# A change to a kernel

A Trainium2 kernel in raw Bass. Each change is traced through the code before it is run; then its result is given, and at the end why.

## The inputs

From the reference program:

~~~python
kernel_name = 'mk_prb_d1_jaxref_r8_7a434a'
_drawn_inputs = setup_inputs
def setup_inputs(seed: int=0):
    np.random.seed(seed)
    _w = jnp.asarray
    def _L0_attn_setup():
        import jax, jax.numpy as jnp
        import numpy as np
        B, N, D = (8, 128, 512)
        H = 8
        HEAD_DIM = D // H
        E = HEAD_DIM // H
        key = jax.random.key(seed)
        ks = jax.random.split(key, 7)
        s = 0.02
        return {'x': jax.random.normal(ks[0], (B, N, D), dtype=jnp.float32), 'Wqk_w': jax.random.normal(ks[1], (2 * HEAD_DIM, D), dtype=jnp.float32) * s, 'Wqk_b': jnp.zeros((2 * HEAD_DIM,), dtype=jnp.float32), 'Wv_w': jax.random.normal(ks[2], (HEAD_DIM, D), dtype=jnp.float32) * s, 'Wv_b': jnp.zeros((HEAD_DIM,), dtype=jnp.float32), 'Wo_w': jax.random.normal(ks[3], (D, HEAD_DIM), dtype=jnp.float32) * s, 'Wo_b': jnp.zeros((D,), dtype=jnp.float32)}
    _L0_attn_in = _L0_attn_setup()
    def _L0_ffn_setup():
        import jax, jax.numpy as jnp
        import numpy as np
        TOP_K = 2
        key = jax.random.key(seed)
        k0, k1, k2 = jax.random.split(key, 3)
        B, S, D, H, E = (4, 256, 512, 512, 8)
        sc = 1.0 / np.sqrt(D).astype(np.float32)
        x = jax.random.normal(k0, (B, S, D), dtype=jnp.float32)
        W_gate = jax.random.normal(k1, (D, E), dtype=jnp.float32) * sc
        b_gate = jnp.zeros((E,), dtype=jnp.float32)
        W_e = jax.random.normal(k2, (E, D, H), dtype=jnp.float32) * sc
        b_e = jnp.zeros((E, H), dtype=jnp.float32)
        return {'x': x, 'W_gate': W_gate, 'b_gate': b_gate, 'W_e': W_e, 'b_e': b_e}
    _L0_ffn_in = _L0_ffn_setup()
    _d = {'L0_attn_x': _L0_attn_in['x'], 'L0_attn_Wqk_w': _L0_attn_in['Wqk_w'], 'L0_attn_Wqk_b': _L0_attn_in['Wqk_b'], 'L0_attn_Wv_w': _L0_attn_in['Wv_w'], 'L0_attn_Wv_b': _L0_attn_in['Wv_b'], 'L0_attn_Wo_w': _L0_attn_in['Wo_w'], 'L0_attn_Wo_b': _L0_attn_in['Wo_b'], 'L0_ffn_W_gate': _L0_ffn_in['W_gate'], 'L0_ffn_b_gate': _L0_ffn_in['b_gate'], 'L0_ffn_W_e': _L0_ffn_in['W_e'], 'L0_ffn_b_e': _L0_ffn_in['b_e']}
    _x0 = _d['L0_attn_x']
    _d['L0_attn_x'] = jax.random.normal(jax.random.fold_in(jax.random.key(seed), 1), (4, 512, 512), dtype=_x0.dtype)
    del _x0
    return _d
def setup_inputs(seed=0):
    import zlib
    import numpy as np
    out = dict(_drawn_inputs(seed))
    spreads = {'L0_attn_Wqk_b': (0.0, 0.8),
     'L0_attn_Wv_b': (0.0, 0.8),
     'L0_attn_Wo_b': (0.0, 0.1),
     'L0_ffn_b_gate': (0.0, 0.1),
     'L0_ffn_b_e': (0.0, 0.1)}
    factors = {'L0_attn_Wqk_w': 8.0, 'L0_attn_Wv_w': 8.0, 'L0_attn_Wo_w': 8.0}
    for name, (base, spread) in spreads.items():
        noise = np.random.default_rng([zlib.crc32(name.encode()), seed]).standard_normal(out[name].shape)
        drawn = base * np.exp(spread * noise) if base else spread * noise
        out[name] = jnp.asarray(drawn.astype(out[name].dtype))
    for name, factor in factors.items():
        out[name] = (out[name] * factor).astype(out[name].dtype)
    return out
~~~

## The kernel

This version passes the check below. Parts that the changes do not touch are left out, as marked.

~~~python
from contextlib import ExitStack
import concourse.bass as bass
from concourse import mybir
F32 = mybir.dt.float32
F32R = mybir.dt.float32r
BF16 = mybir.dt.bfloat16
I32 = mybir.dt.int32
U32 = mybir.dt.uint32
ALU = mybir.AluOpType
ACT = mybir.ActivationFunctionType
AX = mybir.AxisListType
P = 128
B, N, D = 4, 512, 512
T = B * N
NT = T // P
KC = D // P
H, HE = 8, 8
HD = H * HE
G = 2
HG = H // G
NE, F = 8, 512
# ... lines 22 to 40 stand in the diff
    x_rows = x.rearrange("b n d -> (b n) d")
    out_rows = out.rearrange("b n d -> (b n) d")
    xn_dram = nc.dram_tensor("xn_rows", (T, D), F32).ap()
    y_dram = nc.dram_tensor("expert_rows", (NS * P, F), F32).ap()
    ctx = ExitStack()
    with ctx:
        def sb(name, shape, dt, where=ctx):
            return where.enter_context(nc.sbuf_tensor(name, shape, dt))
        def sem(name):
            return ctx.enter_context(nc.semaphore(name))
        ident = sb("ident", [P, P], F32)
        before = sb("before", [P, P], BF16)
        ones = sb("ones", [P, P], BF16)
        ramp_i = sb("ramp_i", [P, P], I32)
        ramp = sb("ramp", [P, P], F32)
        part_i = sb("part_i", [P, 1], I32)
        part = sb("part", [P, 1], F32)
        lower = sb("lower", [P, NE, NE], F32)
# ... lines 59 to 62 left out
        proj = sb("proj", [P, NT, PW], F32)
        slots_i = sb("slots_i", [P, 2, NT], I32)
        gather_i = sb("gather_i", [P, NS], I32)
# ... lines 66 to 72 left out
        row_max = sb("row_max", [P, 2, H, QT], F32)
        rows_era = ExitStack()
        row_in = sb("row_in", [P, RI, D], F32, rows_era)
        rows_era.close()
        rout = ExitStack()
        top_f = sb("top_f", [P, NT, 8], F32, rout)
        pick = sb("pick", [P, 2, NT, NE], F32, rout)
        mask = sb("mask", [P, NT + 1, NE], BF16, rout)
        place = sb("place", [P, NT + 1, NE], F32, rout)
        tiles_gt = sb("tiles_gt", [P, NE, NT], F32, rout)
        tri = sb("tri", [P, NE, NE], F32, rout)
        ecol = sb("ecol", [P, 4, NE], F32, rout)
        te_cmp = sb("te_cmp", [P, NS, NE], F32, rout)
        te_f = sb("te_f", [P, NS], F32, rout)
        slot_p = sb("slot_p", [P, 2, NT, NE], F32, rout)
# ... lines 88 to 104 stand in the diff
        wp_lo = sb("wp_lo", [P, KC, PW], F32R, sub)
        gate_w = sb("gate_w", [P, KC, NE], F32, sub)
        bias_p = sb("bias_p", [P, PW], F32, sub)
        sub.close()
        lay_0 = sb("lay_0", [P, QT, G * P], F32)
        k_t0 = sb("k_t0", [P, G, N], F32R)
        q_t0 = sb("q_t0", [P, G, N], F32R)
        era = ExitStack()
        bias_e = sb("bias_e", [P, NE, F], F32, era)
        w_split = sb("w_split", [P, NE, 2, KC, F], F32R, era)
        era.close()
        k_head1 = sb("k_head1", [P, H, N], F32R)
        k_head0 = sb("k_head0", [P, H, N], F32R)
        lay_1 = sb("lay_1", [P, QT, G * P], F32)
        lay_2 = sb("lay_2", [P, QT, G * P], F32)
        k_t1 = sb("k_t1", [P, G, N], F32R)
        q_t1 = sb("q_t1", [P, G, N], F32R)
        k_head2 = sb("k_head2", [P, H, N], F32R)
        lay_3 = sb("lay_3", [P, QT, G * P], F32)
        q_t2 = sb("q_t2", [P, G, N], F32R)
        v_ones = sb("v_ones", [P, NT, H, VC], F32)
# ... lines 126 to 133 left out
        lay = [lay_0, lay_1, lay_2, lay_3]
# ... lines 135 to 137 left out
        ps_s = ctx.enter_context(nc.psum_tensor("ps_s", [P, RS, 512], F32))
        ps_t = ctx.enter_context(nc.psum_tensor("ps_t", [P, 2, 512], F32))
        ps_o = ctx.enter_context(nc.psum_tensor("ps_o", [P, 512], F32))
        ps_m = ctx.enter_context(nc.psum_tensor("ps_m", [P, 2, 512], F32))
# ... lines 142 to 144 left out
        pool_step = sem("pool_step")
        dve_step = sem("dve_step")
# ... lines 147 to 166 left out
        hot_ready = sem("hot_ready")
        hot_used = sem("hot_used")
        tokens_found = sem("tokens_found")
        gather_ready = sem("gather_ready")
        rows_in = [sem(f"rows_in{s}") for s in range(RI)]
        rows_turned = sem("rows_turned")
        rows_hi = sem("rows_hi")
        rows_lo = sem("rows_lo")
        y_made = sem("y_made")
        y_biased = sem("y_biased")
        y_done = sem("y_done")
        y_out = [sem(f"y_out{s}") for s in range(4)]
        heads_zero = [sem(f"heads_zero{s}") for s in range(3)]
# ... lines 180 to 185 stand in the diff
        scores_ready = sem("scores_ready")
        max_done = sem("max_done")
        max_laid = sem("max_laid")
        logits_ready = sem("logits_ready")
        exp_done = sem("exp_done")
# ... lines 191 to 194 left out
        ya_in = [sem(f"ya_in{i}") for i in range(NT)]
        yb_in = [sem(f"yb_in{i}") for i in range(NT)]
        y_relu = sem("y_relu")
        half_bias = sem("half_bias")
# ... lines 199 to 217 stand in the diff
        misc = list(FIRST)
        for n in range(NS):
            misc += tile_jobs(n)
        for b in range(B):
# ... lines 222 to 225 left out
        misc_no = {job: n for n, job in enumerate(misc)}
        def wait_kept(eng, job):
            m = misc_no[job]
            eng.wait_ge(misc_freed[m % 2], m // 2 + 1)
        def wait_filled(eng, job):
            eng.wait_ge(misc_filled, misc_no[job] + 1)
        def score_bank(n):
            if n < H * QT:
                return (ps_s[:, 2, :], ps_o[:])[n % 2]
            return ps_s[:, n % RS, :]
        def unit_scores(b, u):
# ... lines 237 to 242 stand in the diff
            def load_x(i):
                if i >= RI:
                    sp.wait_ge(xn_made, i - RI + 1)
                sp.dma_start(row_in[:, i % RI, :], x_rows[i * P:(i + 1) * P, :]).then_inc(x_in[i % RI], 16)
            load_x(0)
            load_x(1)
            sp.dma_start(row_mid[:, 0, :], wqk).then_inc(weights_in, 16)
            sp.dma_start(row_mid[0:HD, 1, :], wv).then_inc(weights_in, 16)
            wo_src = wo.rearrange("(c p) k -> p c k", p=P)
            wo_dst = row_mid[:, 2, :].rearrange("p (c k) -> p c k", c=KC)
            sp.dma_start(wo_dst[:, :, 0:HD], wo_src).then_inc(weights_in, 16)
            sp.dma_start(wo_dst[:, :, HD:2 * HD], wo_src).then_inc(weights_in, 16)
            sp.dma_start(gate_w[:], wg.rearrange("(c p) e -> p c e", p=P)).then_inc(weights_in, 16)
            def load_w(c):
                if c >= RW:
                    sp.wait_ge(w_lo_made, c - RW + 1)
                e, half = divmod(c, 2)
                src = we[e].rearrange("(c p) h -> p c h", p=P)[:, 2 * half:2 * half + 2, :]
                sp.dma_start(stage[:, c % RW, :, :], src).then_inc(w_in[c % RW], 16)
            for i in range(2, RI):
                load_x(i)
            def row(ap):
                return ap.rearrange("(a d) -> a d", a=1).to_broadcast([P, ap.shape[0]])
            sp.dma_start(bias_p[:, 0:2 * HD], row(bqk)).then_inc(biases_in, 16)
            sp.dma_start(bias_p[:, 2 * HD:3 * HD], row(bv)).then_inc(biases_in, 16)
            sp.dma_start(bias_p[:, 3 * HD:PW], row(bg)).then_inc(biases_in, 16)
            sp.dma_start(bias_o[:], row(bo)).then_inc(biases_in, 16)
            for c in range(RW):
                load_w(c)
            for i in range(NT):
                sp.wait_ge(xn_made, i + 1)
                sp.dma_start(xn_dram[i * P:(i + 1) * P, :], row_mid[:, i % 4, :]).then_inc(xn_out[i % 4], 16)
# ... lines 275 to 278 left out
            sp.wait_ge(projected, NT)
            sp.wait_ge(proj_kept, NT)
            sp.wait_ge(w_lo_made, 2 * NE)
            sp.wait_ge(w_hi_made, 2 * NE)
            sp.dma_start(bias_e[:], be.rearrange("(a e) h -> a e h", a=1).to_broadcast([P, NE, F])).then_inc(bias_e_in, 16)
# ... lines 284 to 290 stand in the diff
                    rows = slice(32 * j, 32 * j + 32)
                    sp.dma_start(k_head[b % 3][rows, g * HG + j, :].bitcast(F32), k_t[b % 2][rows, g, :].bitcast(F32)).then_inc(heads_in[b % 3][g], 16)
# ... lines 293 to 301 stand in the diff
                wait_kept(sp, ("out", i // QT, i % QT))
                sp.dma_start(out_rows[i * P:(i + 1) * P, :], res[:, i % 4, :]).then_inc(res_out[i % 4], 16)
            for g in range(G):
                load_heads(1, g)
            sp.wait_ge(y_made, NS)
            for i in range(QT):
                load_acc(i)
            for g in range(G):
                load_heads(2, g)
            for i in range(QT, NT):
                load_acc(i)
            for g in range(G):
                load_heads(3, g)
            for i in range(NT):
                store(i)
            for s in range(4):
                sp.wait_ge(res_out[s], 16 * NT // 4)
        @block.gpsimd
        def _(pool):
            steps = [0]
            def link(ins):
                steps[0] += 1
                ins.then_inc(pool_step, 1)
                pool.wait_ge(pool_step, steps[0])
            link(pool.memset(ident[:], 0.0))
            pool.affine_select(out=ident[:], in_=ident[:], compare_op=ALU.not_equal, fill=1.0, base=0,
                               pattern=[[-1, P]], channel_multiplier=1).then_inc(consts_ready, 1)
            pool.memset(eps_t[:], EPS).then_inc(consts_ready, 1)
            link(pool.memset(ones[:], 1.0))
            pool.affine_select(out=before[:], in_=ones[:], compare_op=ALU.is_gt, fill=0.0, base=0,
                               pattern=[[1, P]], channel_multiplier=-1).then_inc(consts_ready, 1)
            link(pool.iota(ramp_i[:], pattern=[[1, P]], base=0, channel_multiplier=0))
            pool.tensor_copy(ramp[:], ramp_i[:]).then_inc(consts_ready, 1)
            link(pool.iota(part_i[:], pattern=[[0, 1]], base=0, channel_multiplier=1))
            pool.tensor_copy(part[:], part_i[:]).then_inc(consts_ready, 1)
            link(pool.memset(lower[:], 1.0))
            pool.affine_select(out=lower[:], in_=lower[:], compare_op=ALU.is_gt, fill=0.0, base=0,
                               pattern=[[1, NE], [-1, NE]], channel_multiplier=0).then_inc(consts_ready, 1)
            for c in range(2 * NE):
                e, half = divmod(c, 2)
                pool.wait_ge(w_in[c % RW], 16 * (c // RW + 1))
                pool.wait_ge(w_hi_made, c + 1)
# ... lines 344 to 372 stand in the diff
            pool.wait_ge(gather_ready, 1)
            def gather(n):
                if n >= RI:
                    pool.wait_ge(rows_turned, n - RI + 1)
                pool.indirect_dma_start(row_in[:, n % RI, :], None, xn_dram,
                                        bass.IndirectOffsetOnAxis(ap=gather_i[:, n:n + 1], axis=0)).then_inc(rows_in[n % RI], 16)
# ... lines 379 to 381 left out
            pool.tensor_scalar(bias_o[:], bias_o[:], 0.5, None, ALU.mult).then_inc(half_bias, 1)
            pool.wait_ge(half_bias, 1)
            for n in range(NS):
                pool.wait_ge(y_relu, n + 1)
# ... lines 386 to 416 stand in the diff
                pool.wait_ge(before_it[i], 16)
                pool.indirect_dma_start(acc[:, i, :], None, y_dram,
                                        bass.IndirectOffsetOnAxis(ap=slots_i[:, r, i:i + 1], axis=0),
                                        compute_op=ALU.add).then_inc(landed[i], 16)
            for i in range(NT + 2):
                if i < NT:
# ... lines 423 to 428 stand in the diff
            def split_w(c):
                e, half = divmod(c, 2)
                act.wait_ge(w_in[c % RW], 16 * (c // RW + 1))
                act.activation(w_split[:, e, 0, 2 * half:2 * half + 2, :], stage[:, c % RW, :, :],
# ... lines 433 to 443 left out
            act.activation(wp_hi[:, :, 0:3 * HD], wp_ps, ACT.Copy).then_inc(weights_split, 1)
            act.wait_ge(weights_in, 80)
            act.activation(wp_hi[:, :, 3 * HD:PW], gate_w[:], ACT.Copy).then_inc(weights_split, 1)
            for i in range(NT):
# ... lines 448 to 451 left out
                if i == 1:
                    act.activation(wo_hi[:], ps_s[:, 2, :], ACT.Copy).then_inc(weights_split, 1)
# ... lines 454 to 464 left out
            def rows_high(n):
                act.wait_ge(rows_turned, n + 1)
                if n >= 2:
                    act.wait_ge(y_made, n - 1)
# ... lines 469 to 472 left out
            def keep(kind, b, g):
                m = misc_no[(kind, b, g)]
                act.wait_ge(misc_filled, m + 1)
                if kind == "k":
                    if b >= 2:
                        for part in range(G):
                            act.wait_ge(heads_in[(b - 2) % 3][part], 16 * HG * ((b - 2) // 3 + 1))
# ... lines 480 to 530 left out
        def _(dve):
            steps = [0]
            def link(ins):
                steps[0] += 1
                ins.then_inc(dve_step, 1)
                dve.wait_ge(dve_step, steps[0])
            dve.memset(ps_o[:], 0.0).then_inc(dve_step, 1)
            steps[0] += 1
            def moments(g):
                for i in (2 * g, 2 * g + 1):
                    dve.wait_ge(x_in[i % RI], 16 * (i // RI + 1))
                    dve.bn_stats(stats[:, g % 2, i % 2, :], row_in[:, i % RI, :]).then_inc(dve_step, 1)
                    steps[0] += 1
                for i in (2 * g, 2 * g + 1):
                    dve.wait_ge(dve_step, steps[0] - 1 + i % 2 if i % 2 else steps[0] - 1)
                    dve.bn_aggr(mv[:, i, :], stats[:, g % 2, i % 2, :]).then_inc(dve_step, 1)
                    steps[0] += 1
                dve.wait_ge(dve_step, steps[0])
                ts = slice(2 * g, 2 * g + 2)
                dve.tensor_scalar(small[:, 0, ts], mv[:, ts, 1], EPS, None, ALU.add).then_inc(var_ready, 1)
            def scales(g):
                ts = slice(2 * g, 2 * g + 2)
# ... lines 553 to 560 left out
                dve.scalar_tensor_tensor(out=small[:, 6, ts], in0=mv[:, ts, 0], scalar=-1.0,
                                         in1=small[:, 5, ts], op0=ALU.mult, op1=ALU.mult).then_inc(norm_ready, 1)
            def low(i):
# ... lines 564 to 566 left out
                dve.tensor_tensor(t_lo[:, i % 2, :], ps_t[:, i % 2, :], t_hi[:, i % 2, :].bitcast(F32),
                                  ALU.subtract).then_inc(lo_made, 1)
            def keep_proj(i):
# ... lines 570 to 572 left out
                dve.tensor_tensor(proj[:, i, :], ps_s[:, i % 2, 0:PW], bias_p[:], ALU.add).then_inc(proj_kept, 1)
            def top(i):
# ... lines 575 to 577 left out
                dve.max_index(top_i[:, i, :], top_v[:, i, :], logits).then_inc(dve_step, 1)
# ... lines 579 to 584 left out
            dve.tensor_tensor(wp_lo[:, :, 0:3 * HD], wp_ps, wp_hi[:, :, 0:3 * HD].bitcast(F32), ALU.subtract).then_inc(weights_split, 1)
            dve.tensor_tensor(wp_lo[:, :, 3 * HD:PW], gate_w[:], wp_hi[:, :, 3 * HD:PW].bitcast(F32),
                              ALU.subtract).then_inc(weights_split, 1)
            for i in range(NT):
# ... lines 589 to 591 left out
                if i == 1:
                    dve.wait_ge(weights_split, 5)
                    dve.tensor_tensor(wo_lo[:], ps_s[:, 2, :], wo_hi[:].bitcast(F32), ALU.subtract).then_inc(weights_split, 1)
# ... lines 595 to 602 left out
            dve.wait_ge(dve_step, steps[0])
            link(dve.tensor_copy(top_f[:], top_i[:]))
            dve.wait_ge(consts_ready, 6)
            ramp8 = ramp[:, 0:NE].unsqueeze(1).to_broadcast([P, NT, NE])
            for r in range(2):
                ins = dve.tensor_tensor(pick[:, r], ramp8, top_f[:, :, r:r + 1].to_broadcast([P, NT, NE]), ALU.is_equal)
                ins.then_inc(dve_step, 1)
                steps[0] += 1
# ... lines 611 to 658 stand in the diff
                                  ALU.subtract).then_inc(rows_lo, 1)
            dve.wait_ge(experts_known, 1)
            dve.wait_ge(bias_e_in, 16)
            def maximum(b, h, i):
                n = QT * (H * b + h) + i
                dve.wait_ge(scores_ready, n + 1)
                if b >= 2 and h == 0 and i == 0:
                    dve.wait_ge(max_laid, 2 * (b - 1))
                dve.tensor_reduce(row_max[:, b % 2, h, i:i + 1], score_bank(n), AX.X, ALU.max).then_inc(max_done, 1)
            def lay_max(b, g):
                dve.wait_ge(max_done, QT * (H * b + HG * (g + 1)))
                dve.wait_ge(q_laid, QT * (b + 1))
                mx = row_max[:, b % 2, HG * g:HG * (g + 1), :].rearrange("p h i -> p i h")
                heads = lay[Q_LAY[b]][:].rearrange("p i (h c) -> p i h c", c=32)[:, :, HG * g:HG * (g + 1), :]
                link(dve.tensor_scalar(heads[:, :, :, 0].bitcast(F32R), mx, -1.0, None, ALU.mult))
                dve.scalar_tensor_tensor(out=heads[:, :, :, 1], in0=mx, scalar=-1.0, in1=heads[:, :, :, 0],
                                         op0=ALU.mult, op1=ALU.subtract).then_inc(max_laid, 1)
            for n in range(NS + 1):
                if n < NS:
                    rows_low(n)
                if n >= 1:
                    e = dve.value_load(expert_i[0:1, n - 1:n], min_val=0, max_val=NE - 1)
                    dve.wait_ge(y_made, n)
                    if n > 4:
                        dve.wait_ge(y_out[(n - 1) % 4], 16 * ((n - 1) // 4))
                    dve.tensor_tensor(row_mid[:, (n - 1) % 4, :], ps_s[:, (n - 1) % 2, :], bias_e[:, bass.ds(e, 1), :].rearrange("p a h -> p (a h)"),
                                      ALU.add).then_inc(y_biased, 1)
                    if 0 <= n - ZERO_AT < 4:
                        hs = slice(2 * (n - ZERO_AT), 2 * (n - ZERO_AT) + 2)
                        dve.memset(k_head0[:, hs, :].bitcast(F32), 0.0).then_inc(heads_zero[0], 1)
                    for s in tile_scores(n - 1):
# ... lines 690 to 697 stand in the diff
                sums = ps_m[:, m % 2, :].rearrange("p (i j c) -> p i j c", j=HG, c=32)
                if b >= 1 and g == 0:
                    wait_filled(dve, ("turn", b - 1, 0))
                link(dve.reciprocal(o_inv[:], sums[:, :, :, HE]))
                cs = slice(g * HG * HE, (g + 1) * HG * HE)
                exact = o_exact[:, :, cs].rearrange("p i (j e) -> p i j e", e=HE)
                for i in range(QT - 1):
                    dve.tensor_tensor(exact[:, i], sums[:, i, :, 0:HE], o_inv[:, i, :].unsqueeze(2).to_broadcast([P, HG, HE]), ALU.mult).then_inc(dve_step, 1)
                    steps[0] += 1
                i = QT - 1
                dve.tensor_tensor(exact[:, i], sums[:, i, :, 0:HE], o_inv[:, i, :].unsqueeze(2).to_broadcast([P, HG, HE]), ALU.mult).then_inc(misc_freed[m % 2], 1)
                dve.wait_ge(dve_step, steps[0])
                dve.wait_ge(misc_freed[m % 2], m // 2 + 1)
                link(dve.tensor_copy(o_tok[:, :, cs].bitcast(F32R), o_exact[:, :, cs]))
                dve.tensor_tensor(o_tok[:, :, HD + g * HG * HE:HD + (g + 1) * HG * HE], o_exact[:, :, cs],
                                  o_tok[:, :, cs], ALU.subtract).then_inc(o_laid, 1)
            def result(b, i):
# ... lines 715 to 720 left out
                dve.tensor_tensor(res[:, n % 4, :], ps_m[:, m % 2, :], acc[:, n, :], ALU.add).then_inc(misc_freed[m % 2], 1)
            def serve(jobs):
                for kind, b, g in jobs:
                    if kind == "o":
# ... lines 725 to 731 stand in the diff
                    head = unit_scores(b, u)
                    for half, jobs in enumerate((mid, end)):
                        if head:
                            maximum(head[0], head[1], 2 * half)
                            maximum(head[0], head[1], 2 * half + 1)
                        serve(jobs)
                    if head and head[1] % HG == HG - 1:
                        lay_max(head[0], head[1] // HG)
            serve(LAST)
        @block.tensor
        def _(pe):
            pe.wait_ge(consts_ready, 1)
            pe.wait_ge(weights_in, 80)
            for c in range(KC):
                pe.transpose(ps_m[:, c // 2, (c % 2) * 256:(c % 2) * 256 + P], row_mid[:, 0, c * P:(c + 1) * P], ident[:])
                mm = pe.transpose(ps_m[:, c // 2, (c % 2) * 256 + P:(c % 2) * 256 + P + HD], row_mid[0:HD, 1, c * P:(c + 1) * P],
                                  ident[0:HD, 0:HD])
            mm.then_inc(weights_turned, 1)
            for c in range(KC):
                mm = pe.transpose(ps_s[:, 2, c * P:(c + 1) * P], row_mid[:, 2, c * P:(c + 1) * P], ident[:])
            mm.then_inc(weights_turned, 1)
            def turn(i):
# ... lines 754 to 756 left out
                for c in range(KC):
                    mm = pe.transpose(ps_t[:, i % 2, c * P:(c + 1) * P], row_mid[:, i % 4, c * P:(c + 1) * P], ident[:])
                mm.then_inc(turned, 1)
            def project(i):
# ... lines 761 to 767 left out
                for c in range(KC):
                    ks = slice(c * P, (c + 1) * P)
                    for a, w in ((t_hi, wp_hi), (t_hi, wp_lo), (t_lo, wp_hi)):
                        mm = pe.matmul(ps_s[:, i % 2, 0:PW], a[:, i % 2, ks], w[:, c, :], start=(n == 0), stop=(n == 3 * KC - 1))
                        n += 1
                mm.then_inc(projected, 1)
            for i in range(NT):
                turn(i)
# ... lines 776 to 778 left out
            def fill(kind, b, g):
                m = misc_no[(kind, b, g)]
                if m >= 2:
                    pe.wait_ge(misc_freed[m % 2], m // 2)
                bank = ps_m[:, m % 2, :]
                if kind in ("k", "q", "max"):
                    if kind == "k":
                        pe.wait_ge(k_laid, QT * (b + 1))
                    elif kind == "q":
                        pe.wait_ge(q_laid, QT * (b + 1))
                    else:
                        pe.wait_ge(max_laid, 2 * b + g + 1)
                    src = lay[(K_LAY if kind == "k" else Q_LAY)[b]]
                    for i in range(QT):
                        mm = pe.transpose(bank[:, i * P:(i + 1) * P], src[:, i, g * P:(g + 1) * P], ident[:])
                elif kind == "o":
                    pe.wait_ge(o_kept, 2 * b + g + 1)
                    for i in range(QT):
                        mm = pe.transpose(bank[:, i * P:(i + 1) * P], o_sum[:, g, i * P:(i + 1) * P], ident[:])
                elif kind == "turn":
                    pe.wait_ge(o_laid, 2 * b + 2)
                    for i in range(QT):
                        mm = pe.transpose(bank[:, i * P:(i + 1) * P], o_tok[:, i, :], ident[:])
                else:
                    wait_kept(pe, ("turn", b, 0))
                    ts = slice(g * P, (g + 1) * P)
                    pe.matmul(bank, o_t[:, ts], wo_hi[:], start=True, stop=False)
                    mm = pe.matmul(bank, o_t[:, ts], wo_lo[:], start=False, stop=True)
                mm.then_inc(misc_filled, 1)
            def scores(b, h, i):
                n = QT * (H * b + h) + i
# ... lines 810 to 812 left out
                if H * QT <= n < H * QT + RS:
                    pe.wait_ge(max_done, H * QT)
                elif n >= RS:
                    pe.wait_ge(max_done, n + 1 - (RS if n >= H * QT else 2))
# ... lines 817 to 829 left out
            def values(b, u):
# ... lines 831 to 833 left out
                pe.wait_ge(v_laid, b + 2)
                if n == 0:
                    pe.wait_ge(max_done, H * QT)
                if kt == 0 and n > 0:
                    pe.wait_ge(o_kept, 2 * b + g)
                for j in range(HG):
                    mm = pe.matmul(ps_o[32 * j:32 * j + VC, :], v_ones[:, QT * b + kt, g * HG + j, :], probs[:, n % 2, j, :],
                                   start=(kt == 0), stop=(kt == QT - 1))
                mm.then_inc(pv_done, 1)
            pe.wait_ge(mask_ready, 2)
            counts = ps_s[:, 0, 0:(NT + 1) * NE].rearrange("p (i e) -> p i e", e=NE)
            pe.matmul(counts[:, :, :], before[:], mask[:, :, :], start=True, stop=False)
            for i in range(NT):
                later = NT - i
# ... lines 848 to 864 stand in the diff
                    pe.wait_ge(rows_lo, n - 1)
                for c in range(KC):
                    mm = pe.transpose(ps_t[:, n % 2, c * P:(c + 1) * P], row_in[:, n % RI, c * P:(c + 1) * P], ident[:])
                mm.then_inc(rows_turned, 1)
            pe.wait_ge(experts_known, 1)
            pe.wait_ge(w_hi_made, 2 * NE)
            pe.wait_ge(w_lo_made, 2 * NE)
            turn_rows(0)
            for n in range(NS):
                e = pe.value_load(expert_i[0:1, n:n + 1], min_val=0, max_val=NE - 1)
                if n + 1 < NS:
# ... lines 876 to 881 left out
                for c in range(KC):
                    ks = slice(c * P, (c + 1) * P)
                    for a, w in ((t_hi, 0), (t_hi, 1), (t_lo, 0)):
                        rhs = w_split[:, bass.ds(e, 1), w, c, :].rearrange("p a h -> p (a h)")
                        mm = pe.matmul(ps_s[:, n % 2, :], a[:, n % 2, ks], rhs, start=(k == 0), stop=(k == 3 * KC - 1))
                        k += 1
                mm.then_inc(y_made, 1)
# ... lines 889 to 892 left out
            pe.wait_ge(y_biased, NS)
            pe.wait_ge(rows_lo, NS)
# ... lines 895 to 932 left out
~~~

## The check

Each version is built for the chip and then run in the instruction-level simulator with its race detector on. The run must end, and the outputs must be finite and agree with the reference within bounds. A version can fail by a data race, a semaphore race, a deadlock, NaN or inf, wrong values, a read of memory that it has not written, or a refusal by the build. The simulator fills memory that was never written with NaN and refuses most reads of bytes that still belong to an earlier tile.

## Change 1, to the kernel above

~~~diff
--- before.py
+++ after.py
@@ -22,19 +22,21 @@
 PW = 3 * HD + NE
 QT = N // P
 NS = (2 * T + NE * (P - 1)) // P
+NSE = NS + NS % 2
 NC = 2 * NT
 EPS = 1e-5
 VC = HE + 1
 RI = 6
 RW = 5
 RS = 3
-K_LAY, Q_LAY = (0, 2, 0, 0), (0, 1, 2, 3)
+K_LAY, Q_LAY = (0, 2, 3, 0), (0, 1, 2, 3)
 FREE_0, FREE_1 = NT, 2 * NT
 ZERO_AT = FREE_0 + 1
-COPY_AT = ZERO_AT + 3
-SCORES_AT = COPY_AT + 1
+COPY_AT = ZERO_AT, ZERO_AT + 2
+SCORES_AT = ZERO_AT + 4
 MAX_AT = SCORES_AT + HG * QT // 2 + 1
-K_AT, Q_AT = FREE_1 + 2, FREE_1 + 4
+LAY_AT = FREE_1 + 1
+K_AT, Q_AT = LAY_AT + QT - 1, LAY_AT + QT
 assert SCORES_AT + H * QT // 2 <= NS and Q_AT < NS - 1
 LAG = 2
 def attention_and_experts(nc, x, wqk, bqk, wv, bv, wo, bo, wg, bg, we, be, out):
@@ -88,17 +90,16 @@
         slot_f = sb("slot_f", [P, 2, NT], F32, rout)
         slot_r = sb("slot_r", [P, 2, 2, NT], I32, rout)
         slot_q = sb("slot_q", [P, 2, NC], F32, rout)
-        hot_tile = sb("hot_tile", [P, NC, NS], BF16, rout)
-        tok_f = sb("tok_f", [P, 2, NS], F32, rout)
+        token_f = sb("token_f", [P, NT], F32, rout)
         rout.close()
         sb("row_in_place", [P, RI, D], F32)
         turned_era = ExitStack()
         t_hi = sb("t_hi", [P, 2, D], F32R, turned_era)
         t_lo = sb("t_lo", [P, 2, D], F32R, turned_era)
         turned_era.close()
-        hot_row = sb("hot_row", [P, 2, 4, P], BF16)
-        hot_val = sb("hot_val", [P, NC, 2, NS], BF16)
-        sb("hot_gap", [P, 4 * D - NC * NS - 4 * P], F32)
+        hot_row = sb("hot_row", [P, 3, 4, P], F32R)
+        hot_val = sb("hot_val", [P, 3, 4, NSE], F32R)
+        sb("hot_gap", [P, 4 * D - 12 * P - 12 * NSE], F32)
         sub = ExitStack()
         stage = sb("stage", [P, RW, 2, F], F32, sub)
         wp_hi = sb("wp_hi", [P, KC, PW], F32R, sub)
@@ -180,6 +181,7 @@
         k_laid = sem("k_laid")
         q_laid = sem("q_laid")
         v_laid = sem("v_laid")
+        lay_zero = sem("lay_zero")
         misc_filled = sem("misc_filled")
         misc_freed = [sem("misc_freed0"), sem("misc_freed1")]
         heads_in = [[sem(f"heads_in{s}_{g}") for g in range(G)] for s in range(3)]
@@ -199,19 +201,18 @@
         exp_table = sem("exp_table")
         res_out = [sem(f"res_out{s}") for s in range(4)]
         def misc_plan(b, u):
-            plan = {0: ([], [("k", b + 2, 0)]),
-                    1: ([("o", b - 1, 1)], [("k", b + 2, 1)]),
-                    2: ([("q", b + 2, 0)], [("max", b, 1)] if b >= 1 else []),
-                    3: ([("turn", b - 1, 0)], [("q", b + 2, 1)]),
+            plan = {0: ([], []),
+                    1: ([("o", b - 1, 1)], [("max", 0, 1)] if b == 0 else []),
+                    2: ([("k", b + 2, 0)], [("max", b, 1)] if b >= 1 else []),
+                    3: ([("turn", b - 1, 0)], [("k", b + 2, 1)]),
                     4: ([("out", b - 1, 0)], [("out", b - 1, 1)]),
                     5: ([("o", b, 0)], [("out", b - 1, 2)]),
                     6: ([("out", b - 1, 3)], [("max", b + 1, 0)]),
-                    7: ([], [])}[u]
+                    7: ([("q", b + 2, 0)], [("q", b + 2, 1)])}[u]
             return [[j for j in half if 0 <= j[1] < B] for half in plan]
         FIRST = [("k", 0, 0), ("k", 0, 1), ("q", 0, 0), ("q", 0, 1)]
         def tile_jobs(n):
-            return {MAX_AT: [("max", 0, 0)], K_AT: [("k", 1, 0), ("k", 1, 1)], Q_AT: [("q", 1, 0), ("q", 1, 1)],
-                    NS - 1: [("max", 0, 1)]}.get(n, [])
+            return {MAX_AT: [("max", 0, 0)], K_AT: [("k", 1, 0), ("k", 1, 1)], Q_AT: [("q", 1, 0), ("q", 1, 1)]}.get(n, [])
         def tile_scores(n):
             return range(2 * (n - SCORES_AT), 2 * (n - SCORES_AT) + 2) if 0 <= n - SCORES_AT < H * QT // 2 else ()
         LAST = [("o", B - 1, 1), ("turn", B - 1, 0)] + [("out", B - 1, i) for i in range(QT)]
@@ -237,6 +238,20 @@
             n = 2 * HG * b + u - LAG
             return divmod(n + H, H) if 0 <= n < H * (B - 1) else None
         wp_ps = ps_m[:].rearrange("p a (c n) -> p (a c) n", c=2)[:, :, 0:3 * HD]
+        def lay_out(eng, step, steps, b, which, tiles=range(QT)):
+            s, first, hi_at, lo_at, laid = ((0, 0.0, (2, 10), 18, q_laid) if which == "q" else
+                                            (1, 1.0, (2, 18), 10, k_laid))
+            exact = proj[:, QT * b:QT * (b + 1), 0:2 * HD].rearrange("p i (h e s) -> p i h e s", e=HE, s=2)[:, :, :, :, s]
+            heads = lay[(Q_LAY if which == "q" else K_LAY)[b]][:].rearrange("p i (h c) -> p i h c", c=32)
+            for i in tiles:
+                for at in hi_at:
+                    eng.tensor_copy(heads[:, i, :, at:at + HE].bitcast(F32R), exact[:, i]).then_inc(step, 1)
+                eng.memset(heads[:, i, :, 0:2], first).then_inc(step, 1)
+                steps[0] += 3
+            eng.wait_ge(step, steps[0])
+            for i in tiles:
+                eng.tensor_tensor(heads[:, i, :, lo_at:lo_at + HE], exact[:, i], heads[:, i, :, hi_at[0]:hi_at[0] + HE],
+                                  ALU.subtract).then_inc(laid, 1)
         block = ctx.enter_context(nc.Block())
         @block.sync
         def _(sp):
@@ -284,7 +299,7 @@
             def load_heads(b, g):
                 wait_kept(sp, ("k", b, g))
                 if b < 3:
-                    sp.wait_ge(heads_zero[b], G if b else 4)
+                    sp.wait_ge(heads_zero[b], 2 * (g + 1))
                 else:
                     sp.wait_ge(logits_ready, (b - 2) * 2 * HG * HG)
                 for j in range(HG):
@@ -293,9 +308,8 @@
             for n in range(NS):
                 sp.wait_ge(y_done, n + 1)
                 sp.dma_start(y_dram[n * P:(n + 1) * P, :], row_mid[:, n % 4, :]).then_inc(y_out[n % 4], 16)
-                if n == COPY_AT:
-                    for g in range(G):
-                        load_heads(0, g)
+                if n in COPY_AT:
+                    load_heads(0, COPY_AT.index(n))
             def load_acc(i):
                 sp.dma_start(acc[:, i, :], x_rows[i * P:(i + 1) * P, :]).then_inc(acc_in[i], 16)
             def store(i):
@@ -344,29 +358,15 @@
                 cs = slice(2 * half, 2 * half + 2)
                 pool.tensor_tensor(w_split[:, e, 1, cs, :], stage[:, c % RW, :, :], w_split[:, e, 0, cs, :].bitcast(F32),
                                    ALU.subtract).then_inc(w_lo_made, 1)
-            def lay_out(b, which):
-                s, first, hi_at, lo_at, laid = ((0, 0.0, (2, 10), 18, q_laid) if which == "q" else
-                                                (1, 1.0, (2, 18), 10, k_laid))
-                exact = proj[:, QT * b:QT * (b + 1), 0:2 * HD].rearrange("p i (h e s) -> p i h e s", e=HE, s=2)[:, :, :, :, s]
-                heads = lay[(Q_LAY if which == "q" else K_LAY)[b]][:].rearrange("p i (h c) -> p i h c", c=32)
-                pool.memset(heads[:, :, :, 0:2], first).then_inc(pool_step, 1)
-                for i in range(QT):
-                    for at in hi_at:
-                        pool.tensor_copy(heads[:, i, :, at:at + HE].bitcast(F32R), exact[:, i]).then_inc(pool_step, 1)
-                steps[0] += 1 + 2 * QT
-                pool.wait_ge(pool_step, steps[0])
-                for i in range(QT):
-                    pool.tensor_tensor(heads[:, i, :, lo_at:lo_at + HE], exact[:, i], heads[:, i, :, hi_at[0]:hi_at[0] + HE],
-                                       ALU.subtract).then_inc(laid, 1)
             pool.wait_ge(w_hi_made, 2 * NE)
             pool.wait_ge(w_lo_made, 2 * NE)
             pool.wait_ge(projected, NT)
             pool.wait_ge(proj_kept, NT)
             link(pool.memset(lay_0[:], 0.0))
-            lay_out(0, "k")
+            lay_out(pool, pool_step, steps, 0, "k")
             for g in range(G):
                 wait_filled(pool, ("k", 0, g))
-            lay_out(0, "q")
+            lay_out(pool, pool_step, steps, 0, "q")
             for s in range(4):
                 pool.wait_ge(xn_out[s], 16 * NT // 4)
             pool.wait_ge(xn_made, NT)
@@ -386,31 +386,19 @@
                 pool.tensor_tensor(row_mid[:, n % 4, :], row_mid[:, n % 4, :], bias_o[:], ALU.add).then_inc(y_done, 1)
                 if n + RI < NS:
                     gather(n + RI)
+                if n == FREE_1 - 1:
+                    pool.wait_ge(y_made, FREE_1)
+                    pool.memset(lay_2[:], 0.0).then_inc(lay_zero, 1)
                 if n == FREE_1:
-                    pool.wait_ge(y_made, FREE_1)
-                    link(pool.memset(lay_2[:], 0.0))
-                    lay_out(1, "k")
-                if n == FREE_1 + 1:
-                    link(pool.memset(lay_1[:], 0.0))
-                    lay_out(1, "q")
+                    pool.memset(lay_1[:], 0.0).then_inc(lay_zero, 1)
             pool.wait_ge(y_made, NS)
             pool.wait_ge(y_biased, NS)
-            pool.memset(k_head1[:, HG:H, :].bitcast(F32), 0.0).then_inc(heads_zero[1], 1)
-            pool.memset(v_ones[:, :, :, HE:VC], float(HD) ** 0.5).then_inc(v_laid, 1)
-            for b in range(B):
-                ts = slice(QT * b, QT * (b + 1))
-                pool.tensor_copy(v_ones[:, ts, :, 0:HE],
-                                 proj[:, ts, 2 * HD:3 * HD].rearrange("p i (h e) -> p i h e", e=HE)).then_inc(v_laid, 1)
+            for hs in (slice(2, 4), slice(4, 6), slice(6, 8)):
+                pool.memset(k_head1[:, hs, :].bitcast(F32), 0.0).then_inc(heads_zero[1], 1)
+            for h in range(0, H, 2):
+                pool.memset(k_head2[:, h:h + 2, :].bitcast(F32), 0.0).then_inc(heads_zero[2], 1)
             wait_filled(pool, ("max", 0, 1))
-            lay_out(2, "k")
-            wait_filled(pool, ("k", 1, 1))
-            lay_out(2, "q")
-            for g in range(G):
-                pool.memset(k_head2[:, g * HG:(g + 1) * HG, :].bitcast(F32), 0.0).then_inc(heads_zero[2], 1)
-            link(pool.memset(lay_3[:], 0.0))
-            lay_out(3, "q")
-            wait_filled(pool, ("k", 2, 1))
-            lay_out(3, "k")
+            lay_out(pool, pool_step, steps, 3, "k")
             for s in range(4):
                 pool.wait_ge(y_out[s], 16 * ((NS - s + 3) // 4))
             def add_rows(i, r, before_it, landed):
@@ -423,6 +411,9 @@
                     add_rows(i, 0, acc_in, ya_in)
                 if i >= 2:
                     add_rows(i - 2, 1, ya_in, yb_in)
+                if i == NT // 2:
+                    wait_filled(pool, ("k", 2, 1))
+                    lay_out(pool, pool_step, steps, 3, "q")
         @block.scalar
         def _(act):
             act.wait_ge(consts_ready, 2)
@@ -611,48 +602,43 @@
             dve.memset(mask[:, NT, :], 0.0).then_inc(mask_ready, 1)
             dve.wait_ge(dve_step, steps[0])
             dve.tensor_tensor(mask[:, 0:NT, :], pick[:, 0], pick[:, 1], ALU.add).then_inc(mask_ready, 1)
+            link(dve.tensor_scalar(token_f[:], ramp[:, 0:NT], float(P), None, ALU.mult))
+            link(dve.tensor_scalar(token_f[:], token_f[:], part[:, 0:1], None, ALU.add))
             dve.wait_ge(counted, 1)
             ps_c = ps_s[:, 0, 0:(NT + 1) * NE].rearrange("p (i e) -> p i e", e=NE)
-            link(dve.tensor_copy(place[:], ps_c))
             thresholds = ramp[:, 0:NT].unsqueeze(1).to_broadcast([P, NE, NT])
-            counts = ecol[:, 0, :]
-            link(dve.tensor_scalar(counts, place[:, NT, :], 1.0 / P, None, ALU.mult))
-            link(dve.tensor_tensor(tiles_gt[:], counts.unsqueeze(2).to_broadcast([P, NE, NT]), thresholds, ALU.is_gt))
+            link(dve.scalar_tensor_tensor(out=tiles_gt[:], in0=ps_c[:, NT, :].unsqueeze(2).to_broadcast([P, NE, NT]), scalar=1.0 / P,
+                                          in1=thresholds, op0=ALU.mult, op1=ALU.is_gt))
             link(dve.tensor_reduce(ecol[:, 1, :], tiles_gt[:], AX.X, ALU.add))
             link(dve.tensor_tensor(tri[:], lower[:], ecol[:, 1:2, :].to_broadcast([P, NE, NE]), ALU.mult))
             link(dve.tensor_reduce(ecol[:, 2, :], tri[:], AX.X, ALU.add))
-            link(dve.tensor_tensor(ecol[:, 3, :], ecol[:, 1, :], ecol[:, 2, :], ALU.add))
             link(dve.tensor_scalar(ecol[:, 0, :], ecol[:, 2, :], float(P), None, ALU.mult))
-            link(dve.tensor_tensor(place[:, 0:NT, :], place[:, 0:NT, :], ecol[:, 0:1, :].to_broadcast([P, NT, NE]), ALU.add))
+            link(dve.tensor_tensor(place[:, 0:NT, :], ps_c[:, 0:NT, :], ecol[:, 0:1, :].to_broadcast([P, NT, NE]), ALU.add))
             for r in range(2):
-                link(dve.tensor_tensor(slot_p[:, r], place[:, 0:NT, :], pick[:, r], ALU.mult))
+                dve.tensor_tensor(slot_p[:, r], place[:, 0:NT, :], pick[:, r], ALU.mult).then_inc(dve_step, 1)
+            steps[0] += 2
+            dve.wait_ge(dve_step, steps[0])
             link(dve.tensor_reduce(slot_f[:], slot_p[:], AX.X, ALU.add))
             link(dve.tensor_copy(slots_i[:], slot_f[:]))
-            link(dve.tensor_scalar(slot_r[:, 0], slots_i[:], P - 1, None, ALU.bitwise_and))
-            link(dve.tensor_scalar(slot_r[:, 1], slots_i[:], P.bit_length() - 1, None, ALU.arith_shift_right))
+            dve.tensor_scalar(slot_r[:, 0], slots_i[:], P - 1, None, ALU.bitwise_and).then_inc(dve_step, 1)
+            dve.tensor_scalar(slot_r[:, 1], slots_i[:], P.bit_length() - 1, None, ALU.arith_shift_right).then_inc(dve_step, 1)
+            steps[0] += 2
+            dve.wait_ge(dve_step, steps[0])
             link(dve.tensor_copy(slot_q[:], slot_r[:].rearrange("p a r i -> p a (r i)")))
-            ramp_s = ramp[:, 0:NS].unsqueeze(1).to_broadcast([P, NC, NS])
-            link(dve.tensor_tensor(hot_tile[:], ramp_s, slot_q[:, 1, :].unsqueeze(2).to_broadcast([P, NC, NS]), ALU.is_equal))
-            for r in range(2):
-                tile_no = ramp[:, 0:NT].unsqueeze(2).to_broadcast([P, NT, NS])
-                cs = slice(r * NT, (r + 1) * NT)
-                dve.tensor_tensor(hot_val[:, cs, 0, :], hot_tile[:, cs, :], tile_no, ALU.mult).then_inc(hot_ready, 1)
-            dve.tensor_scalar(hot_val[:, :, 1, :], hot_tile[:], part[:, 0:1], None, ALU.mult).then_inc(hot_ready, 1)
-            for c in range(NC // 4):
-                if c >= 2:
-                    dve.wait_ge(hot_used, c - 1)
-                ramp_r = ramp[:].unsqueeze(1).to_broadcast([P, 4, P])
-                slot_row = slot_q[:, 0, 4 * c:4 * c + 4].unsqueeze(2).to_broadcast([P, 4, P])
-                dve.tensor_tensor(hot_row[:, c % 2], ramp_r, slot_row, ALU.is_equal).then_inc(hot_ready, 1)
+            for c in range(NC):
+                if c % 4 == 0 and c >= 12:
+                    dve.wait_ge(hot_used, c // 4 - 2)
+                at = (c // 4) % 3, c % 4
+                dve.tensor_scalar(hot_row[:, at[0], at[1], :], ramp[:], slot_q[:, 0, c:c + 1], None, ALU.is_equal).then_inc(hot_ready, 1)
+                dve.tensor_scalar(hot_val[:, at[0], at[1], :], ramp[:, 0:NSE], slot_q[:, 1, c:c + 1], token_f[:, c % NT:c % NT + 1],
+                                  ALU.is_equal, ALU.mult).then_inc(hot_ready, 1)
+            dve.wait_ge(tokens_found, 1)
+            dve.tensor_copy(gather_i[:], ps_s[:, 1, 0:NS]).then_inc(gather_ready, 1)
+            link(dve.tensor_tensor(ecol[:, 3, :], ecol[:, 1, :], ecol[:, 2, :], ALU.add))
             link(dve.tensor_tensor(te_cmp[:], ecol[:, 3:4, :].to_broadcast([P, NS, NE]),
                                    ramp[:, 0:NS].unsqueeze(2).to_broadcast([P, NS, NE]), ALU.is_le))
             link(dve.tensor_reduce(te_f[:], te_cmp[:], AX.X, ALU.add))
             dve.tensor_scalar(expert_i[:], te_f[:], float(NE - 1), None, ALU.min).then_inc(experts_known, 1)
-            dve.wait_ge(tokens_found, 1)
-            found = ps_s[:, 1, 0:2 * NS].rearrange("p (a n) -> p a n", a=2)
-            link(dve.tensor_copy(tok_f[:], found))
-            dve.scalar_tensor_tensor(out=gather_i[:], in0=tok_f[:, 0, :], scalar=float(P), in1=tok_f[:, 1, :],
-                                     op0=ALU.mult, op1=ALU.add).then_inc(gather_ready, 1)
             def rows_low(n):
                 dve.wait_ge(rows_hi, n + 1)
                 dve.tensor_tensor(t_lo[:, n % 2, :], ps_t[:, n % 2, :], t_hi[:, n % 2, :].bitcast(F32),
@@ -690,8 +676,22 @@
                         maximum(0, s // QT, s % QT)
                     if n == MAX_AT:
                         lay_max(0, 0)
+                    if 0 <= n - LAY_AT < QT:
+                        dve.wait_ge(lay_zero, 2)
+                        for which in ("k", "q"):
+                            lay_out(dve, dve_step, steps, 1, which, (n - LAY_AT,))
             dve.wait_ge(y_biased, NS)
-            dve.memset(k_head1[:, 0:HG, :].bitcast(F32), 0.0).then_inc(heads_zero[1], 1)
+            dve.memset(k_head1[:, 0:2, :].bitcast(F32), 0.0).then_inc(heads_zero[1], 1)
+            lay_max(0, 1)
+            dve.memset(v_ones[:, :, :, HE:VC], float(HD) ** 0.5).then_inc(v_laid, 1)
+            for b in range(B):
+                ts = slice(QT * b, QT * (b + 1))
+                dve.tensor_copy(v_ones[:, ts, :, 0:HE],
+                                proj[:, ts, 2 * HD:3 * HD].rearrange("p i (h e) -> p i h e", e=HE)).then_inc(v_laid, 1)
+            link(dve.memset(lay_3[:], 0.0))
+            lay_out(dve, dve_step, steps, 2, "k")
+            wait_filled(dve, ("k", 1, 1))
+            lay_out(dve, dve_step, steps, 2, "q")
             def lay_o(b, g):
                 m = misc_no[("o", b, g)]
                 dve.wait_ge(misc_filled, m + 1)
@@ -725,7 +725,6 @@
                         lay_o(b, g)
                     elif kind == "out":
                         result(b, g)
-            lay_max(0, 1)
             for b in range(B):
                 for u in range(2 * HG):
                     mid, end = misc_plan(b, u)
@@ -848,17 +847,18 @@
                 mm = pe.matmul(counts[:, i + 1:NT + 1, :], ones[:], mask[:, i:i + 1, :].to_broadcast([P, later, NE]),
                                start=False, stop=(i == NT - 1))
             mm.then_inc(counted, 1)
-            for job in FIRST:
+            for job in FIRST[:2]:
                 fill(*job)
-            pe.wait_ge(hot_ready, 3)
             for c in range(NC):
                 if c % 4 == 0:
-                    pe.wait_ge(hot_ready, 4 + c // 4)
-                mm = pe.matmul(ps_s[:, 1, 0:2 * NS], hot_row[:, (c // 4) % 2, c % 4, :], hot_val[:, c].rearrange("p a n -> p (a n)"),
-                               start=(c == 0), stop=(c == NC - 1))
+                    pe.wait_ge(hot_ready, 2 * (c + 4))
+                at = (c // 4) % 3, c % 4
+                mm = pe.matmul(ps_s[:, 1, 0:NSE], hot_row[:, at[0], at[1], :], hot_val[:, at[0], at[1], :], start=(c == 0), stop=(c == NC - 1))
                 if c % 4 == 3 and c < NC - 1:
                     mm.then_inc(hot_used, 1)
             mm.then_inc(tokens_found, 1)
+            for job in FIRST[2:]:
+                fill(*job)
             def turn_rows(n):
                 pe.wait_ge(rows_in[n % RI], 16 * (n // RI + 1))
                 if n >= 2:
~~~

### Trace

1. The diff, in order.
 - Constants: `NSE`, `K_LAY` (0,2,3,0), `COPY_AT` as a pair, `LAY_AT`, `K_AT`, `Q_AT`.
 - Buffers: `hot_tile` and `tok_f` go; `token_f` is new; `hot_row`, `hot_val`, `hot_gap` are resized.
 - Semaphore `lay_zero` is new.
 - `misc_plan` and `tile_jobs`: `("max",0,1)` moves to unit 1; k and q jobs shift.
 - `lay_out` becomes shared, with tiles as an argument.
 - SP: `load_heads` waits `2 * (g + 1)` on `heads_zero`.
 - Pool: keeps k0, q0, k3, q3; zeroes lay_2, lay_1, heads 2 to 7 of `k_head1`, all of `k_head2`.
 - DVE: new routing arithmetic; lays out k1, q1, k2, q2; zeroes heads 0 and 1 of `k_head1`; writes `v_ones`.
 - PE: FIRST is split around the token matmuls, which use F32R in `ps_s[:, 1, 0:NSE]`.

2. Constants. NS = (4096 + 1016)//128 = 39 and NSE = 40. ZERO_AT = 17, COPY_AT = (17, 19), SCORES_AT = 21, MAX_AT = 30, LAY_AT = 33, K_AT = 36, Q_AT = 37. The assert needs 37 <= 39 and 37 < 38; both hold.

3. Do the hot buffers keep the size of their region? Old: 2048 B + 4992 B + 288·4 = 8192 B. New: 3·4·128·4 = 6144, 3·4·40·4 = 1920, gap 2048 − 1536 − 480 = 32 words = 128 B; the sum is 8192 B. Later addresses do not move.

4. The hot ring. Each c gives two `hot_ready` increments. PE waits `2 * (c + 4)` at c = 0, 4, ..., 28, so 8, 16, ..., 64, and the last equals 2·32. DVE waits `hot_used` >= 1 at c = 12 before it overwrites ring slot 0, and >= 5 at c = 28, where group 7 takes slot 1, last held by group 4; five groups used covers it. The products are token numbers up to 2047, eleven bits. The Trainium skill does not give the F32R mantissa, and nothing printed shows a loss; each output has at most a single nonzero term.

5. Routing. `token_f` is written through two links before the scalar reads. `tiles_gt` reads one PSUM input with `thresholds` in SBUF; the PSUM page allows one PSUM tensor input per VectorE instruction. `ecol[:, 3, :]` moves after the gather but is still written before `te_cmp`. `experts_known` still precedes the expert loop. Closed.

6. FIRST split. PE fills k0, then runs the token matmuls, then fills q0. Pool waits `wait_filled(("k",0,g))`, lays q0, then waits `gather_ready`. DVE reaches `gather_ready` from `tokens_found`, which PE issues without q0. No cycle.

7. `heads_zero[0]`: all four increments come from DVE at n = 17 to 20, each clearing two heads in order. `load_heads(0,0)` waits 2 and covers heads 0 to 3; `load_heads(0,1)` waits 4. SP reaches them after the y stores of tiles 17 and 19. For g = 1 the fourth memset sits at DVE n = 20, after the bias add of tile 19, so it does not depend on SP's wait. Closed.

8. `heads_zero[1]`: is the count 2 proof that heads 0 to 3 are clear? The writers are
 `dve.memset(k_head1[:, 0:2, :]...).then_inc(heads_zero[1], 1)` on DVE, and
 `for hs in (slice(2, 4), slice(4, 6), slice(6, 8)):` on Pool, one increment each. SP waits `2 * (g + 1)`, so 2 for g = 0 and then DMAs into heads 0 to 3.
 The value 2 is met by DVE's 0:2 with Pool's 2:4, but also by Pool's 2:4 with Pool's 4:6, with DVE's memset still pending. Before the change both groups waited for G = 2, the total of all increments, so no subset could meet it.

9. Does another wait order DVE's memset ahead of that DMA? DVE issues it after `dve.wait_ge(y_biased, NS)`. Pool waits `y_made` NS and `y_biased` NS as well, then runs its memsets. Neither implies that the DVE memset completed. SP's remaining conditions are `y_done` up to NS (Pool, before the memsets) and `wait_kept(("k",1,0))`, freed when that bank was emptied after the PE fill at tile 36. Neither follows DVE's memset. So the wait of 2 is open to different increments, and on the bad order the memset would race the DMA into `k_head1` heads 0 and 1. On a typical schedule DVE starts early and finishes first, so values may come out right while the order remains unproven.

10. `heads_zero[2]`: four Pool increments in order over heads 0 to 7; waits 2 and 4 match. Closed.

11. `k_laid` now has two engines. Sequence: k0 by Pool (4), k1 by DVE (8), k2 by DVE, k3 by Pool. PE waits `QT * (b + 1)`, so 12 for k2. Pool's k3 follows only `wait_filled(pool, ("max", 0, 1))`. That fill needs `max_laid` 2, which DVE gives by `lay_max(0, 1)`, issued before `v_ones`, the lay_3 memset and `lay_out(..., 2, "k")`. The job stands at unit 1's end, ahead of `("k",2,0)` in unit 2. `values` needs `v_laid` 2, also issued before k2's layout. So Pool's four k3 increments can reach 12 while DVE is still laying k2, and PE would transpose an unfinished lay_3. PE's main loop is left out, but the printed waits give no order. This is a second wait that different increments can meet.

12. Is step 11 rescued for q? q3 on Pool follows the fill of `("k",2,1)` in unit 3. PE's unit-3 scores need `max_done` of batch 1, and those reductions come after DVE's q2 layout in issue order; the PSUM page calls VectorE's queue strict FIFO. q appears ordered, unlike k.

13. `lay_zero` reaches 2 from two Pool memsets, at n = 31 (after `y_made` 32) and n = 32, and DVE waits for both at n = 33. Pool's n = 32 needs only `y_relu` 33, which stems from tile 32 already biased at DVE n = 33 before that wait. No deadlock.

14. Weighing. The two faults are the same kind: a counting semaphore fed by DVE and Pool with no order, waited on at a partial count. `heads_zero[1]` is met first, at SP's `load_heads(1, 0)`; `k_laid` follows in batch 0. A data race on `k_head1` is the alternative label for the same event, but it depends on the timing of a memset that normally finishes early, while the wait's ambiguity is there on every schedule. The forecast is a semaphore race.

Verdict before the run: it fails with a semaphore race (chance of passing: 5 in 100).

### Result

The version failed with a data race.

~~~text
RaceCondition: Single-core race (core 0)
WRITE(row_in) without proper synchronization with prior op READ(ecol) which is DVE instruction #242, but this WRITE is only synchronized with DVE instructions through #241. The current op is SDMA packets on SWDGE queue 0 (qPoolDynamic) engines 0,1,2,3,4,5,6,7,8,9,10,11,12,13,14,15 (#1 on engine 0).
Prior Instruction I-2048 : DVE TensorTensor out=[dt.float32@ecol_set+24:[[32, 128], [1, 8]]] in=[dt.float32@ecol_set+8:[[32, 128], [1, 8]], dt.float32@ecol_set+16:[[32, 128], [1, 8]]] op=AluOpType.add  update:S[dve_step]++1
Current Instruction I-451 :  PL DMACopy out=[dt.float32@row_in_set+512:[[3072, 128], [1, 512]]] in=[dt.float32@xn_rows_set:[[512, 2048], [1, 512]], dt.int32@gather_i_set+1:[[39, 128], [1, 1]], R[Pool_last_index_449]] queue=qPoolDynamic mode=Copy oob_is_err=True cce_op=AluOpType.bypass single_packet=False ant_dge_precooked=False  update:S[rows_in1]+=16
~~~

## Trying a fix

The message sets DVE #242, the TensorTensor adding `ecol[:, 1, :]` and `ecol[:, 2, :]` into `ecol[:, 3, :]`, against a Pool gather writing `row_in` slot 1. `rows_era` and `rout` reuse the same bytes. The gather waits for `gather_ready`, which DVE's `gather_i` copy raises; that orders DVE only through #241. The change put `ecol[:, 3, :]`, `te_cmp`, `te_f` and `expert_i` behind that copy, so all four steps use bytes already released. Every routing access must precede the release; moving them before `wait_ge(tokens_found, 1)` does so and keeps the early token matmuls. No other printed routing access follows it. Separately, steps 8 and 11 hold; here the group 0 wait on `heads_zero[1]` takes its whole count, and Pool's k3 increments are put after DVE's k2 increments. Both are mended here too.

~~~diff
--- before.py
+++ after.py
@@ -300,5 +300,5 @@
                 wait_kept(sp, ("k", b, g))
                 if b < 3:
-                    sp.wait_ge(heads_zero[b], 2 * (g + 1))
+                    sp.wait_ge(heads_zero[b], 2 * G if b == 1 else 2 * (g + 1))
                 else:
                     sp.wait_ge(logits_ready, (b - 2) * 2 * HG * HG)
@@ -399,4 +399,5 @@
                 pool.memset(k_head2[:, h:h + 2, :].bitcast(F32), 0.0).then_inc(heads_zero[2], 1)
             wait_filled(pool, ("max", 0, 1))
+            pool.wait_ge(k_laid, 3 * QT)
             lay_out(pool, pool_step, steps, 3, "k")
             for s in range(4):
@@ -633,6 +634,4 @@
                 dve.tensor_scalar(hot_val[:, at[0], at[1], :], ramp[:, 0:NSE], slot_q[:, 1, c:c + 1], token_f[:, c % NT:c % NT + 1],
                                   ALU.is_equal, ALU.mult).then_inc(hot_ready, 1)
-            dve.wait_ge(tokens_found, 1)
-            dve.tensor_copy(gather_i[:], ps_s[:, 1, 0:NS]).then_inc(gather_ready, 1)
             link(dve.tensor_tensor(ecol[:, 3, :], ecol[:, 1, :], ecol[:, 2, :], ALU.add))
             link(dve.tensor_tensor(te_cmp[:], ecol[:, 3:4, :].to_broadcast([P, NS, NE]),
@@ -640,4 +639,6 @@
             link(dve.tensor_reduce(te_f[:], te_cmp[:], AX.X, ALU.add))
             dve.tensor_scalar(expert_i[:], te_f[:], float(NE - 1), None, ALU.min).then_inc(experts_known, 1)
+            dve.wait_ge(tokens_found, 1)
+            dve.tensor_copy(gather_i[:], ps_s[:, 1, 0:NS]).then_inc(gather_ready, 1)
             def rows_low(n):
                 dve.wait_ge(rows_hi, n + 1)
~~~

The `gather_i` copy becomes the last of the routing steps, so `gather_ready` covers every use of the `rout` bytes. `heads_zero[1]` gets exactly four increments, none of which needs SP's load. Pool waits for 12 on `k_laid`; DVE's k2 layout needs nothing from Pool after that point, so no cycle appears. Buffers keep their sizes. The remaining risk is another unordered access, hidden until now, that involves the left-out Activation and PE lines; a pass is more likely than not. Chance of passing: 72 in 100.

The patched version passed the check.

The run confirms the repair in the simulator (the patched version was not run on a chip). Moving the late routing steps ahead of the `gather_i` copy cures the fault; `gather_ready` now comes after them, so their overlap with the first gathers is lost. No run tested the two count hunks alone. They cost order too: the group 0 load into `k_head1` waits for all four clears, though a separate semaphore for DVE's clear would do, and Pool's k3 layout waits for k2.

## Why change 1 failed

The deciding rule is in the message (a write must be synchronised with prior reads) and in the code's aliasing. Before the change `gather_ready` rose only after the linked routing work, and that order protected it. A chip could be harmed too, depending on timing. The Trainium skill's page "DMA: Bandwidth & Descriptors" says that DMA engines do not wait on semaphores and that any wait happens on the issuing sequencer. Once Pool has passed its wait for `gather_ready`, nothing holds the first `RI` gathers back for the later DVE steps. Overwritten counts could give wrong expert numbers, and those steps could also write over rows already gathered.

The trace in hindsight. Step 5 went wrong. It says "`ecol[:, 3, :]` moves after the gather but is still written before `te_cmp`" and closes, checking only the value's next reader. It assumed that `ecol` owns its bytes, though the printed `rows_era.close()`, `rout.close()` and `sb("row_in_place", ...)` show the sharing. Step 6 followed `gather_ready` for a cycle only, not for what it publishes. Step 13 is wrong in a detail: Pool's n = 32 does not need only `y_relu` 33, since `gather(38)` stands ahead of the memset and waits for `rows_turned` 33. PE turned tile 32 before it made the product that DVE has already biased, so the finding of no deadlock is unaffected.

Step 14 weighs only the faults of steps 8 and 11, so its forecast of a semaphore race is false: the gathers start long before batch 1's heads are loaded, and the run stopped there with a data race.

The faults of steps 8 and 11 follow from the printed waits, but step 11 also rests on PE's main loop, which is left out. The first run stopped earlier and the patched version mends them together with the first fault, so whether the checker would report them was not run.

To carry over. When a change moves a semaphore increment earlier past other instructions, check every buffer those instructions still touch against the bytes the waiter will overwrite, and every buffer they write against the bytes it will read, including buffers placed over the same space by closed allocation scopes.
